# A change to a kernel

A Trainium2 kernel in raw Bass for eight cores. Each change is traced through the code before it is run; then its result is given, and at the end why.

## The inputs

The reference program's inputs, by name, type and shape, before any split over the cores:

~~~text
x: float32 [16, 256, 128]
ctx_512: float32 [16, 1601, 64]
g_xattn: float32 [1]
g_ffn: float32 [1]
L0_xattn_Wk: float32 [128, 128]
L0_xattn_bk: float32 [128]
L0_xattn_Wq: float32 [128, 128]
L0_xattn_bq: float32 [128]
L0_xattn_Wv: float32 [128, 128]
L0_xattn_bv: float32 [128]
L0_xattn_Wck: float32 [64, 128]
L0_xattn_bck: float32 [128]
L0_xattn_Wcq: float32 [128, 128]
L0_xattn_bcq: float32 [128]
L0_xattn_Wcv: float32 [64, 128]
L0_xattn_bcv: float32 [128]
L0_xattn_Wp: float32 [128, 128]
L0_xattn_bp: float32 [128]
L0_ffn_rw1: float32 [128, 512]
L0_ffn_rb1: float32 [512]
L0_ffn_rw2: float32 [512, 8]
L0_ffn_rb2: float32 [8]
L0_ffn_w1: float32 [8, 128, 512]
L0_ffn_b1: float32 [8, 512]
L0_ffn_w2: float32 [8, 512, 128]
L0_ffn_b2: float32 [8, 128]
~~~

## The kernel

This version passes the check below. Parts that the changes do not touch are left out, as marked.

~~~python
from contextlib import ExitStack
import concourse.bass as bass
from concourse import mybir
from concourse.alu_op_type import AluOpType as ALU
F32 = mybir.dt.float32
F32R = mybir.dt.float32r
BF16 = mybir.dt.bfloat16
U32 = mybir.dt.uint32
ACT = mybir.ActivationFunctionType
AX_X = mybir.AxisListType.X
CORES = 8
P = 128
T = 256
C = 128
H = 16
D = C // H
GROUP = 4
GROUPS = H // GROUP
HEAD_ROWS = 4 * D
SHIFT, SHIFT_STEP = 3, 16
HALF = P // 2
HEAD_AT = (0, 2, 1, 3)
VW = D + 1
PAIR = 2
EPS = 1e-5
NEG = -1.0e37
DMA = 16
LEAD = 3
EARLY = 9
WARM_UP = 24
CROSS, SELF = 0, 1
def join_stats(nc, dve, stats, joined, mean, var_eps, joined_1, joined_2, eps_done, count):
    nc.vector.tensor_tensor(joined[:, :, 0:2], stats[:, :, 1:3], stats[:, :, 4:6], ALU.add)
    nc.vector.tensor_tensor(joined[:, :, 2], stats[:, :, 1], stats[:, :, 4], ALU.subtract).then_inc(joined_1, 1)
    dve.wait_ge(joined_1, count)
    nc.vector.tensor_scalar(mean, joined[:, :, 0], 0.5, None, ALU.mult)
    nc.vector.tensor_scalar(joined[:, :, 3], joined[:, :, 1], 1.0 / C, EPS, ALU.mult, ALU.add)
    nc.vector.scalar_tensor_tensor(joined[:, :, 4], joined[:, :, 2], 0.25, joined[:, :, 2], ALU.mult,
                                   ALU.mult).then_inc(joined_2, 1)
    dve.wait_ge(joined_2, count)
    nc.vector.tensor_tensor(var_eps, joined[:, :, 3], joined[:, :, 4], ALU.add).then_inc(eps_done, 1)
def layer(nc, x, ctx_t, w, k_rows, gate_rows, out):
    B = x.shape[0]
    CK, TC = ctx_t.shape[1:]
    NCH = -(-TC // P)
    TAIL = TC - (NCH - 1) * P
    KEYS = T + TC
    KW = T + NCH * P
    STEPS = (NCH - 1) // PAIR + 2
    assert (NCH - 1) % PAIR == 0
    NG = B * GROUPS
    ALL = NG * STEPS
    QUARTERS = 4
    QW = TC // QUARTERS
    LAST_W = TC - (QUARTERS - 1) * QW
    LAST_W += LAST_W % 2
    assert QW % 2 == 0 and LAST_W <= 512
    SCALE = float(D) ** -0.5
    BANKS = 3
    SUB = B * T // P
    E, HID = w["ffn_w"].shape[0], w["rw1"].shape[1]
    M, NE = HID // P, E + 1
    HALVED = 2
    WIDE_FROM = GROUP * (ALL - 10)
    SMALL_BANK = BANKS + 1
    def score_bank(number):
        if number >= WIDE_FROM:
            return (number - WIDE_FROM) % (BANKS + 1)
        s, k = divmod(number, GROUP)
        if k < BANKS:
            return k
        done, d = divmod(s - 1, STEPS)
        small = d in (1, STEPS - LEAD) or (done, d) in ((GROUPS, 2), (GROUPS, 3), (GROUPS + 1, 3), (GROUPS + 1, 4))
        return 0 if small else SMALL_BANK
    def bank_before(number):
        before = number - 1
        while score_bank(before) != score_bank(number):
            before -= 1
        return before
    def hidden_no(e, m, b):
        return b * HALVED * M + e * M + m if e < HALVED else B * HALVED * M + (e - HALVED) * M + m
    def parts_no(e, m, b):
        return b * M + m if e == 1 else B * M + (e - HALVED) * M + m
    UNITS = [("cross", qt, i, kc) for pair in (HEAD_AT[0:2], HEAD_AT[2:4]) for qt in range(2) for kc in range(QUARTERS) for i in pair]
    UNITS += [("self", qt, i, 0) for qt in range(2) for i in (0, 2)]
    NU = len(UNITS)
    FIRST_UNIT_OF = {UNITS.index(("cross", 0, i, 0)): k for k, i in enumerate(HEAD_AT)}
    def half_of(i):
        return slice(i // 2 * HALF, (i // 2 + 1) * HALF)
    UNITS_AHEAD = [5, 3, 4, 5, 4, 5, 5, 5]
    assert len(UNITS_AHEAD) == STEPS and sum(UNITS_AHEAD) == NU
    QSLOTS = 3
    def ahead(s):
        n, pos = divmod(s + LEAD, STEPS)
        if n == 0:
            first, last = (EARLY + (NU - EARLY) * t // (STEPS - LEAD) for t in (s, s + 1))
        else:
            first, last = sum(UNITS_AHEAD[:pos]), sum(UNITS_AHEAD[:pos + 1])
        return n + 1, list(range(first, last))
    with ExitStack() as ctx:
        def sb(name, shape, dt=F32):
            return ctx.enter_context(nc.sbuf_tensor(name, shape, dt))
        def psum(name, shape):
            return ctx.enter_context(nc.psum_tensor(name, shape, F32))
        def sem(name):
            return ctx.enter_context(nc.semaphore(name))
        wc = sb("wc", [P, 2 * C])
        wa = sb("wa", [P, w["wa"].shape[1]])
        wb = sb("wb", [P, w["wb"].shape[1]])
        wq, wk, wcq, bias = wa[:, 0:C], wa[:, C:2 * C], wa[:, 2 * C:3 * C], wa[:, 3 * C:3 * C + 3]
        wv, wp, bv_row, bp_row, gate_in = wb[:, 0:C], wb[:, C:2 * C], wb[:, 2 * C:3 * C], wb[:, 3 * C:4 * C], wb[:, 4 * C:4 * C + 1]
        gate, bp_gated = sb("gate", [P, 1]), sb("bp_gated", [P, C])
        ident_b = sb("ident_b", [P, P], BF16)
# ... lines 114 to 128 left out
        LAST_ROWS = slice(CK - 1, P)
        assert (CK - 1) % 32 == 0
        k_parts = sb("k_parts", [P, 2, KEYS])
        q_parts = sb("q_parts", [P, B, 2, 2, T], F32R)
        kx = sb("kx", [P, GROUPS, KW], F32R)
        KEY_PARTS, QUERY_PARTS = (0, 0, 1), (0, 1, 0)
        q = [sb(f"q{n}", [P, GROUP, 2, T], F32R) for n in range(QSLOTS)]
        v = [sb(f"v{b}", [P, NCH + 2, H, VW]) for b in range(B)]
        max_x, max_s = sb("max_x", [P, GROUP, 2, QUARTERS]), sb("max_s", [P, GROUP, 2])
        neg_max = sb("neg_max", [P, GROUP, 2, 2])
        shift = sb("shift", [P, GROUP * 36], F32R)
        shift_t = sb("shift_t", [P, P], F32R)
        q_rows, head_mask = sb("q_rows", [P, 2, T], F32R), sb("head_mask", [P, GROUP])
        probs = sb("probs", [P, 2, GROUP, PAIR * T])
        y_raw = xn[:, :, :].rearrange("p (s t) c -> p s (t c)", s=2)
        y_rec, y_scaled_sb = sb("y_rec", [P, 4 * GROUP]), sb("y_scaled_sb", [P, 4 * GROUP, D])
        y_tok, y_t = sb("y_tok", [P, B, 2, C]), sb("y_t", [P, T])
        w_raw = ctx_in[:, 0:w["ffn_w"].shape[2]]
        ps_s = psum("ps_s", [P, BANKS, 512])
        ps_a = psum("ps_a", [P, BANKS, 512])
        ps_y = psum("ps_y", [P, 2, T])
        ps_m = psum("ps_m", [P, 512])
        k_flat = k_parts[:, :, :].rearrange("p a n -> p (a n)")
# ... lines 152 to 158 left out
        TR, HW = B * T, M * B * T
        def carve(flat, *widths):
            edges = [sum(widths[:k]) for k in range(len(widths) + 1)]
            assert edges[-1] <= flat.shape[1]
            return [flat[:, a:b] for a, b in zip(edges, edges[1:])]
        def by_m(flat):
            return flat.rearrange("p (m t) -> p m t", t=TR)
# ... lines 166 to 183 left out
        RING_H, RING_O = BANKS, BANKS
# ... lines 185 to 210 left out
        scores_ready, exp_done, pv_done = sem("scores_ready"), sem("exp_done"), sem("pv_done")
# ... lines 212 to 237 left out
        NCK = -(-TC // 512)
        NCV = -(-NCH // 4)
        LATER_COLS = [slice(0, T)] + [slice(T + n * 512, T + min((n + 1) * 512, TC)) for n in range(NCK)]
        LATER_AT = [2, 8, 11, 14, 16]
        assert len(LATER_AT) == len(LATER_COLS)
        CV_BANK = NCV + len(LATER_COLS)
        FIRST_ADDED_AT = [(4, 1), (4, 3), (5, 1)]
        CV_AT = list(range(18, 30))
        ROUTER_STEPS = [ALL - 5, ALL - 4]
        block = ctx.enter_context(nc.Block())
        @block.sync
        def _(sp):
            def load_later_keys(g):
                rows = slice(g * GROUP * D, (g + 1) * GROUP * D)
                for a, part in enumerate(KEY_PARTS):
                    sp.dma_start(kx[a:P:4, g, 0:KEYS].bitcast(F32), k_rows[rows, part, :]).then_inc(kx_in[g], DMA)
            def load_keys(g, cols, done):
                rows = slice(g * GROUP * D, (g + 1) * GROUP * D)
                for a, part in enumerate(KEY_PARTS):
                    if done is kx_in[0] and a == 2 and cols.start == T:
                        sp.wait_ge(ck_lo, NCK)
                    if a == 0:
                        sp.wait_ge(ones_set, g + 1)
                    sp.dma_start(kx[a:P:4, g, cols].bitcast(F32), k_parts[rows, part, cols]).then_inc(done, DMA)
            def load_query_rows(n, kinds, done):
                b, g = divmod(n, GROUPS)
                rows = slice(g * GROUP * D, (g + 1) * GROUP * D)
                for a, part in enumerate(QUERY_PARTS):
                    sp.dma_start(q_rows[a:P:4, kinds, :].bitcast(F32), q_parts[rows, b, part, kinds, :].bitcast(F32)).then_inc(done, DMA)
            def load_queries(n):
                sp.wait_ge(spread_done, n)
                if n == 1:
                    sp.wait_ge(first_spread, GROUP)
                if n == GROUPS:
                    sp.wait_ge(later_lo, 1)
                load_query_rows(n, slice(0, 2), rows_in)
            def store_shift(n):
                sp.wait_ge(shift_t_done, n + 1)
                dst = q[n % QSLOTS][SHIFT:P:SHIFT_STEP, :, :, :].bitcast(F32).rearrange("p i s n -> p (i s n)")
                sp.dma_start(dst, shift_t[:, :].bitcast(F32)).then_inc(shift_in, DMA)
            def load_weights(e):
                if e == 0:
                    sp.wait_ge(ck_ps, B * NCK)
                    sp.wait_ge(cv_ps, B * NCV)
                else:
                    sp.wait_ge(w_split, e)
                src = w["rw1"] if e == 0 else w["ffn_w"][e - 1]
                sp.dma_start(w_raw[:, 0:src.shape[1]], src).then_inc(w_loaded, DMA)
# ... lines 286 to 303 left out
            load_keys(0, slice(0, T), first_own_in)
            load_keys(1, slice(0, KEYS), kx_in[1])
            load_queries(1)
            for n, cols in enumerate(LATER_COLS):
# ... lines 308 to 310 left out
            for g in range(2, GROUPS):
                load_keys(g, slice(0, KEYS), kx_in[g])
            load_queries(2)
            load_weights(0)
            for n in range(1, NG):
                store_shift(n)
                if n == 2:
                    sp.wait_ge(later_k_stored, len(LATER_COLS) * DMA)
                if 2 <= n <= GROUPS + 1:
                    sp.wait_ge(scores_ready, GROUP * STEPS * (n - 1))
                    load_later_keys(n - 2)
                if n + 2 < NG:
                    load_queries(n + 2)
                load_weights(n)
            for e in range(NG, NE):
                load_weights(e)
            sp.wait_ge(gates_t_done, 1)
# ... lines 328 to 338 left out
        def _(pe):
            read_by = {}
            def after_read(bank, reader, count):
                if bank in read_by:
                    pe.wait_ge(*read_by[bank])
                read_by[bank] = (reader, count)
            def score_bank_free(s, k):
                number = GROUP * s + k
                if number < BANKS:
                    pe.wait_ge(*read_by["s", number])
                elif score_bank(number) == SMALL_BANK:
                    after_read("m", exp_done, number + 1)
                elif number == WIDE_FROM + BANKS:
                    pe.wait_ge(unit_reduced, NU * NG)
                else:
                    pe.wait_ge(exp_done, bank_before(number) + 1)
            def scores(s, first):
                n, d = divmod(s, STEPS)
                g, pair = n % GROUPS, HEAD_AT[first:first + 2]
                for k in (first, first + 1):
                    score_bank_free(s, k)
                if d == 0 and first == 0:
                    if n < GROUPS:
                        pe.wait_ge(pads_set, 1)
                    pe.wait_ge(shift_in, (n + 1) * DMA)
                out = [score_banks[score_bank(GROUP * s + k)] for k in (first, first + 1)]
                q_k = [q[n % QSLOTS][half_of(i), i, :, :] for i in pair]
                k_k = [kx[half_of(i), g, :] for i in pair]
                if d < STEPS - 2:
                    for c in range(PAIR):
                        k0 = T + (PAIR * d + c) * P
                        for j in range(2):
                            mm = pe.matmul(out[j][:, c * T:(c + 1) * T], k_k[j][:, k0:k0 + P], q_k[j][:, CROSS, :], start=True, stop=True)
                            if c == PAIR - 1:
                                mm.then_inc(scores_ready, 1)
                else:
                    own, at = (0, T) if d == STEPS - 2 else (1, 0)
                    if own == 0:
                        for j in range(2):
                            pe.matmul(out[j][:, 0:T], k_k[j][:, KW - P:KW], q_k[j][:, CROSS, :], start=True, stop=True)
                    for j in range(2):
                        pe.matmul(out[j][:, at:at + T - own * P], k_k[j][:, own * P:(own + 1) * P], q_k[j][:, SELF, own * P:T],
                                  start=True, stop=True).then_inc(scores_ready, 1)
            def unit(n, u):
                b, g = divmod(n, GROUPS)
                number = NU * n + u
                if n == 0:
                    if u == 0:
                        pe.wait_ge(kx_in[0], 3 * DMA)
                    if u in FIRST_UNIT_OF:
                        pe.wait_ge(first_spread, FIRST_UNIT_OF[u] + 1)
                    if u == NU - GROUP:
                        pe.wait_ge(first_own_in, 3 * DMA)
                        pe.wait_ge(spread_done, 1)
                        pe.wait_ge(mask_set, 1)
                elif u == 0:
                    pe.wait_ge(kx_in[g], (b + 1) * 3 * DMA)
                    pe.wait_ge(spread_done, n + 1)
                if number < BANKS:
                    pe.wait_ge(*read_by["a", number])
                else:
                    pe.wait_ge(unit_reduced, number - BANKS + 1)
                kind, qt, i, kc = UNITS[u]
                out, q_n = ps_a[:, number % BANKS, :], q[n % QSLOTS]
                if kind == "cross":
                    width, k0 = (QW, T + kc * QW) if kc < QUARTERS - 1 else (LAST_W, KEYS - LAST_W)
                    mm = pe.matmul(out[:, 0:width], q_n[half_of(i), i, CROSS, qt * P:(qt + 1) * P], kx[half_of(i), g, k0:k0 + width],
                                   start=True, stop=True)
                else:
                    own = slice(qt * P, (qt + 1) * P)
                    both = out.rearrange("p (h n) -> p h n", n=T)
                    pe.matmul(both[:, :, own], ident_b[:, :], mask_q[:, :].unsqueeze(1).broadcast_to([P, 2, P]),
                              start=True, stop=False, skip_group_check=True)
                    for h in range(2):
                        mm = pe.matmul(both[:, h, 0:(qt + 1) * P], q_n[half_of(i), i + h, SELF, own], kx[half_of(i), g, 0:(qt + 1) * P],
                                       start=False, stop=(h == 1), skip_group_check=True)
                mm.then_inc(unit_ready, 1)
            def pv(s):
                n, d = divmod(s, STEPS)
                b, g = divmod(n, GROUPS)
                if d == 0:
                    if n > 0:
                        pe.wait_ge(y_copied, n)
                    else:
                        pe.wait_ge(y_zeroed, 1)
                        pe.wait_ge(v_ones_set, 1)
                    if g == 0:
                        pe.wait_ge(cv_done, (b + 1) * NCV)
                        pe.wait_ge(v_done, 1)
                if d < STEPS - 2:
                    pe.wait_ge(exp_done, GROUP * (s + 1))
                else:
                    pe.wait_ge(probs_masked, 2 * n + d - (STEPS - 2) + 1)
                for c in range(PAIR if d < STEPS - 1 else 1):
                    t = PAIR * d + c
                    for i in range(GROUP):
                        p_i, v_i, y_i = probs[:, s % 2, i, :], v[b][:, t, GROUP * g + i, :], ps_y[32 * i:32 * i + VW, :, :]
                        if t < NCH:
                            keys = P if t < NCH - 1 else TAIL
                            mm = pe.matmul(y_i[:, CROSS, :], v_i[0:keys, :], p_i[0:keys, c * T:(c + 1) * T],
                                           start=(t == 0), stop=(t == NCH - 1))
                        elif t == NCH:
                            mm = pe.matmul(y_i[:, SELF, :], v_i, p_i[:, T:2 * T], start=True, stop=False)
                        else:
                            mm = pe.matmul(y_i[:, SELF, P:T], v_i, p_i[:, 0:P], start=False, stop=True)
                mm.then_inc(pv_done, 1)
            def shift_job(n):
                pe.wait_ge(shift_lo, n + 1)
                after_read("m", shift_t_done, n + 1)
                pe.transpose(ps_m[:, 0:P], shift[:, 0:P].bitcast(F32),
                             ident[:, :]).then_inc(shift_ps, 1)
            def turn_y(n):
                pe.wait_ge(y_copied, n + 1)
                after_read("m", y_scaled, n + 1)
                for st in range(2):
                    for t in range(2):
                        at = (2 * st + t) * P
                        mm = pe.transpose(ps_m[:, at:at + P], y_raw[:, st, t * P:(t + 1) * P], ident[:, :])
                mm.then_inc(y_turned, 1)
            def turn_heads(b):
                pe.wait_ge(y_added, GROUPS * (b + 1))
                after_read("m", x1_done, b + 1)
                for t in range(2):
                    mm = pe.transpose(ps_m[:, t * P:(t + 1) * P], y_tok[:, b, t, :], ident[:, :])
                mm.then_inc(yt_ps, 1)
            def project(b):
                pe.wait_ge(yt_done, b + 1)
                for t in range(2):
                    mm = pe.matmul(ps_m[:, T + t * C:T + (t + 1) * C], y_t[:, t * P:(t + 1) * P], wp, start=True, stop=True)
                mm.then_inc(out_ps, 1)
            def ck_job(b, n, name, bank):
                after_read(name, *((ck_lo, n + 1) if b == 0 else (later_hi, n + 2)))
                k0, k1 = n * 512, min((n + 1) * 512, TC)
                pe.matmul(bank[:, 0:k1 - k0], wc[:, 0:C], ctx_in[:, k0:k1], start=True, stop=True).then_inc(ck_ps, 1)
            def cv_chunk(b, ch, name, bank):
                n, at = divmod(ch, 4)
                if at == 0:
                    after_read(name, cv_done, b * NCV + n + 1)
                keys = P if ch < NCH - 1 else TAIL
                mm = pe.matmul(bank[0:keys, at * C:(at + 1) * C], ctx_in[:, ch * P:ch * P + keys],
                               wc[:, C:2 * C], start=True, stop=True)
                if at == 3 or ch == NCH - 1:
                    mm.then_inc(cv_ps, 1)
            def qk_job(b, name, bank):
                after_read(name, *((qk_lo, 1) if b == 0 else (later_hi, 1)))
                tokens = xn_t[:, b * T:(b + 1) * T]
                pe.matmul(bank[:, 0:T], wq, tokens, start=True, stop=True)
                pe.matmul(bank[:, T:2 * T], wk, tokens, start=True, stop=True).then_inc(qk_ps, 1)
            def turn_rows(b):
                pe.wait_ge(rows_n_done, b + 1)
                after_read("m", x_lo_done, b + 1)
                for t in range(2):
                    mm = pe.transpose(ps_m[:, t * P:(t + 1) * P], rows_n[:, 2 * b + t, :], ident[:, :])
                mm.then_inc(turned, 1)
            def up(e, m, b=0):
                n = hidden_no(e, m, b)
                if n < RING_H - 1:
                    pe.wait_ge(unit_reduced, NU * NG)
                elif n == RING_H - 1:
                    pe.wait_ge(exp_done, GROUP * ALL)
                else:
                    pe.wait_ge(silu_done, n - RING_H + 1)
                if e < HALVED and m == 0:
                    pe.wait_ge(x_hi_done, b + 1)
                if b == 0 and m == 0:
                    pe.wait_ge(w_split, e + 1)
                cols = slice(m * P, (m + 1) * P)
                rows = slice(b * T, (b + 1) * T) if e < HALVED else slice(0, TR)
                bank = ps_h[:, (n + 1) % RING_H, 0:rows.stop - rows.start]
                pe.matmul(bank, up_hi[:, e, cols], x_hi[:, rows], start=True, stop=False)
                pe.matmul(bank, up_lo[:, e, cols], x_hi[:, rows], start=False, stop=False)
                if e < HALVED and m == 0:
                    pe.wait_ge(x_lo_done, b + 1)
                pe.matmul(bank, up_hi[:, e, cols], x_lo[:, rows], start=False, stop=True).then_inc(up_ready, 1)
            def router_down(b, t):
                if b == 0 and t == 0:
                    pe.wait_ge(fb_in, DMA)
                    pe.wait_ge(y_copied, NG)
                if t == 0:
                    pe.wait_ge(silu_done, hidden_no(0, M - 1, b) + 1)
                t += 2 * b
                for m in range(M):
                    mm = pe.matmul(ps_t[:, t * E:(t + 1) * E], hid[0][:, m, t * P:(t + 1) * P],
                                   rw2_sb[:, m, :], start=(m == 0), stop=(m == M - 1))
                if t % 2 == 1:
                    mm.then_inc(logits_ps, 1)
            def down(e, m, b=0):
                pe.wait_ge(hid_hi_done, parts_no(e, m, b) + 1)
                if m == 0:
                    if e > RING_O:
                        pe.wait_ge(weighed_done, e - RING_O)
                    elif e == 1:
                        pe.wait_ge(exp_done, GROUP * ALL)
                rows = slice(b * T, (b + 1) * T) if e < HALVED else slice(0, TR)
                bank, hs = ps_o[:, (e - 1) % RING_O, rows], e % 2
# ... lines 534 to 539 left out
            def transpose_gates():
                pe.wait_ge(gates_done, 1)
                for t in range(SUB):
                    mm = pe.transpose(ps_t[0:E, t * P:(t + 1) * P], gates[:, t, :], ident[:, :])
                mm.then_inc(gates_ps, 1)
            def turn_sum():
                pe.wait_ge(added, E - 2)
                for t in range(SUB):
                    rows = slice(t * P, (t + 1) * P)
                    mm = pe.transpose(ps_t[:, rows], acc[:, rows], ident[:, :])
                mm.then_inc(sum_ps, 1)
            def turn_last():
                after_read("m", y_done, 1)
                for b in range(B):
                    pe.wait_ge(last_weighed, b + 1)
                    for t in range(2 * b, 2 * b + 2):
                        rows = slice(t * P, (t + 1) * P)
                        mm = pe.transpose(last_banks[b][:, (t - 2 * b) * P:(t - 2 * b + 1) * P], weighed[:, E % 2, rows], ident[:, :])
                    mm.then_inc(ffn_out_ps, 1)
            s_bank = [(("s", n), ps_s[:, n, :]) for n in range(BANKS)]
            a_bank = [(("a", n), ps_a[:, n, :]) for n in range(BANKS)]
            pe.wait_ge(idents_zero, 3)
            for _ in range(WARM_UP):
                pe.matmul(ps_m[:, :], mask_q[:, :], mask_q[:, :].unsqueeze(1).broadcast_to([P, 4, P]), start=True, stop=True)
            pe.wait_ge(idents_set, 2)
            pe.wait_ge(xn_done, 1)
# ... lines 566 to 571 left out
            after_read(a_bank[1][0], cq_lo, 1)
            pe.matmul(a_bank[1][1], wcq, xn_t[:, :], start=True, stop=True).then_inc(cq_ps, 1)
            pe.wait_ge(wc_in, DMA)
            pe.wait_ge(ctx_loaded[0], DMA)
            for n in range(NCK):
                ck_job(0, n, *(s_bank + a_bank)[n])
            qk_job(0, *a_bank[2])
            for ch in range(NCH):
                cv_chunk(0, ch, *s_bank[ch // 4 % BANKS])
            pe.wait_ge(wb_in, DMA)
            after_read("m", v_done, 1)
            for t in range(SUB):
                mm = pe.matmul(ps_m[:, t * C:(t + 1) * C], xn_t[:, t * P:(t + 1) * P], wv, start=True, stop=True)
            mm.then_inc(v_ps, 1)
            for u in range(NU):
                unit(0, u)
                if u == LATER_AT[0]:
                    qk_job(1, *s_bank[NCV % BANKS])
                elif u in LATER_AT:
                    if u == LATER_AT[1]:
                        pe.wait_ge(ctx_loaded[1], DMA)
                    n = LATER_AT.index(u)
                    ck_job(1, n - 1, *s_bank[(NCV + n) % BANKS])
                if u in CV_AT:
                    ch = CV_AT.index(u)
                    cv_chunk(1, ch, *s_bank[(CV_BANK + ch // 4) % BANKS])
            shift_job(0)
            for u in range(EARLY - GROUP):
                unit(1, u)
                for ch in range(len(CV_AT), NCH) if u == 2 else ():
                    cv_chunk(1, ch, *s_bank[(CV_BANK + ch // 4) % BANKS])
            for k in range(GROUP):
                unit(1, EARLY - GROUP + k)
                if k % 2 == 1:
                    scores(0, k - 1)
            for s in range(ALL):
                n, units = ahead(s)
                done, d = divmod(s, STEPS)
                for k in range(GROUP):
                    if n < NG:
                        for u in units[k:k + 1]:
                            unit(n, u)
                    if k == GROUP - 1 and d == 1 and done > 0:
                        turn_y(done - 1)
                    if s + 1 < ALL and k % 2 == 1:
                        scores(s + 1, k - 1)
                if n < NG:
                    for u in units[GROUP:]:
                        unit(n, u)
                if d == STEPS - LEAD and done + 1 < NG:
                    shift_job(done + 1)
                if done == GROUPS and d == 2:
                    turn_heads(0)
                if done == GROUPS and d == 3:
                    project(0)
                if done == GROUPS + 1 and d == 3:
                    turn_rows(0)
                if s in ROUTER_STEPS:
                    up(0, ROUTER_STEPS.index(s))
                pv(s)
            up(0, RING_H - 1)
            turn_y(NG - 1)
            up(0, RING_H)
            up(1, 0)
            turn_heads(B - 1)
            up(1, 1)
            project(B - 1)
            up(1, 2)
            up(1, 3)
            router_down(0, 0)
            router_down(0, 1)
            down(1, 0)
            down(1, 1)
            turn_rows(1)
            down(1, 2)
            down(1, 3)
            for e in range(HALVED):
                for m in range(M):
                    up(e, m, 1)
            for t in range(2):
                router_down(1, t)
            for e in range(HALVED, NE):
                for m in range(M):
                    if e < E:
                        up(e, m)
                    elif m < M - 1:
                        for n in (0, 1) if m == 0 else (m + 1,):
                            up(e, n)
# ... lines 660 to 667 left out
        def _(act):
            def exp(s, k):
                number, i, d = GROUP * s + k, HEAD_AT[k], s % STEPS
                if k == 0 and s >= 2:
                    act.wait_ge(pv_done, s - 1)
                act.wait_ge(scores_ready, number + 1)
                n = PAIR * T if d < STEPS - 1 else P
                act.activation(probs[:, s % 2, i, 0:n], score_banks[score_bank(number)][:, 0:n], ACT.Exp, scale=SCALE).then_inc(exp_done, 1)
            def copy_y(n):
                act.wait_ge(pv_done, STEPS * (n + 1))
                if n >= 1:
                    act.wait_ge(y_turned, n)
                act.activation(y_raw[:, :, :], ps_y[:, :, :], ACT.Copy).then_inc(y_copied, 1)
            def copy_heads(b):
                act.wait_ge(yt_ps, b + 1)
                if b > 0:
                    act.wait_ge(out_ps, b)
                act.activation(y_t[:, :], ps_m[:, 0:T], ACT.Copy).then_inc(yt_done, 1)
            def shift_rows(n):
                act.wait_ge(shift_ps, n + 1)
                if n > 0:
                    act.wait_ge(shift_in, n * DMA)
                act.activation(shift_t[:, :], ps_m[:, 0:P], ACT.Copy).then_inc(shift_t_done, 1)
            def ck(n, bank):
                act.wait_ge(ck_ps, n + 1)
                k0, k1 = n * 512, min((n + 1) * 512, TC)
                act.activation(k_parts[:, 0, T + k0:T + k1].bitcast(F32R), bank[:, 0:k1 - k0], ACT.Copy).then_inc(ck_hi, 1)
            def cv(b, n, bank):
                act.wait_ge(cv_ps, b * NCV + n + 1)
                full = min(4 * n + 4, NCH - 1) - 4 * n
                a = None
                if full > 0:
                    a = act.activation(v[b][:, 4 * n:4 * n + full, :, 0:D],
                                       bank[:, 0:full * C].rearrange("p (a h d) -> p a h d", h=H, d=D), ACT.Copy)
                if 4 * n + 4 >= NCH:
                    a = act.activation(v[b][0:TAIL, NCH - 1, :, 0:D],
                                       bank[0:TAIL, full * C:(full + 1) * C].rearrange("p (h d) -> p h d", d=D), ACT.Copy)
                a.then_inc(cv_done, 1)
            def later_qk(bank):
                act.wait_ge(qk_ps, 2)
                act.activation(later_q, bank[:, 0:T], ACT.Identity, bias=bias[:, 0:1])
                act.activation(q_parts[:, 1, 0, SELF, :], bank[:, 0:T], ACT.Identity, bias=bias[:, 0:1])
                act.activation(later_k[:, 1, 0:T], bank[:, T:2 * T], ACT.Identity, bias=bias[:, 1:2])
                act.activation(later_k[:, 0, 0:T].bitcast(F32R), bank[:, T:2 * T], ACT.Identity, bias=bias[:, 1:2]
                               ).then_inc(later_hi, 1)
            def later_ck(n, bank):
                act.wait_ge(ck_ps, NCK + n)
                cols = LATER_COLS[n]
                act.activation(later_k[:, 1, cols], bank[:, 0:cols.stop - cols.start], ACT.Copy)
                act.activation(later_k[:, 0, cols].bitcast(F32R), bank[:, 0:cols.stop - cols.start], ACT.Copy).then_inc(later_hi, 1)
            def qk(bank):
                act.wait_ge(qk_ps, 1)
                act.activation(q_parts[:, 0, 0, SELF, :], bank[:, 0:T], ACT.Identity, bias=bias[:, 0:1])
                act.activation(k_parts[:, 0, 0:T].bitcast(F32R), bank[:, T:2 * T], ACT.Identity, bias=bias[:, 1:2]).then_inc(qk_hi, 1)
            def rows_hi(b):
                act.wait_ge(turned, b + 1)
                act.activation(x_hi[:, b * T:(b + 1) * T], ps_m[:, 0:T], ACT.Copy).then_inc(x_hi_done, 1)
            def rows_of(e, b):
                return slice(b * T, (b + 1) * T) if e < HALVED else slice(0, TR)
            def silu(e, m, b=0):
                n, rows = hidden_no(e, m, b), rows_of(e, b)
                act.wait_ge(up_ready, n + 1)
                if m == 0 and e == 2:
                    act.wait_ge(logits_ps, B)
                elif m == 0 and e > 2:
                    act.wait_ge(down_ready, e - 2)
                act.activation(hid[e % 2][:, m, rows], ps_h[:, (n + 1) % RING_H, 0:rows.stop - rows.start],
                               ACT.Silu, bias=up_b[:, e, m:m + 1]).then_inc(silu_done, 1)
            def hidden_hi(e, m, b=0):
                rows = rows_of(e, b)
                act.wait_ge(silu_done, hidden_no(e, m, b) + 1)
                act.activation(hid_hi[e % 2][:, m, rows], hid[e % 2][:, m, rows], ACT.Copy).then_inc(hid_hi_done, 1)
            def copy_gates_t():
                act.wait_ge(gates_ps, 1)
                act.activation(gates_t, ps_t[0:E, :], ACT.Copy).then_inc(gates_t_done, 1)
# ... lines 743 to 808 left out
        def _(dve):
            def reduce_unit(n, u):
                number = NU * n + u
                dve.wait_ge(unit_ready, number + 1)
                kind, qt, i, kc = UNITS[u]
                src = ps_a[:, number % BANKS, :]
                if kind == "cross":
                    out, src = max_x[:, i, qt, kc:kc + 1], src[:, 0:QW if kc < QUARTERS - 1 else LAST_W]
                else:
                    out, src = max_s[:, i:i + 2, qt], src.rearrange("p (h n) -> p h n", n=T)[:, :, 0:(qt + 1) * P]
                nc.vector.tensor_reduce(out, src, AX_X, ALU.max).then_inc(unit_reduced, 1)
            def shift_parts(n):
# ... lines 821 to 823 left out
                nc.vector.tensor_reduce(neg_max[:, :, CROSS, :], max_x[:, :, :, :], AX_X, ALU.max, negate=True)
                nc.vector.tensor_scalar(neg_max[:, :, SELF, :], max_s[:, :, :], -1.0, None, ALU.mult).then_inc(neg_done, 1)
                dve.wait_ge(neg_done, n + 1)
                flat = neg_max[:, :, :, :].rearrange("p i s t -> p i (s t)")
# ... lines 828 to 834 left out
            def scale_y(n):
                b, g = divmod(n, GROUPS)
                dve.wait_ge(y_turned, n + 1)
                turned = ps_m[:, :].rearrange("p (a r) -> p a r", r=32)
                nc.vector.reciprocal(y_rec[:, :], turned[:, :, D]).then_inc(y_rec_done, 1)
                dve.wait_ge(y_rec_done, n + 1)
                nc.vector.tensor_tensor(y_scaled_sb[:, :, :], turned[:, :, 0:D],
                                        y_rec[:, :].unsqueeze(2).broadcast_to([P, 4 * GROUP, D]), ALU.mult).then_inc(y_scaled, 1)
                dve.wait_ge(y_scaled, n + 1)
                halves = y_scaled_sb[:, :, :].rearrange("p (s t i) d -> p s t (i d)", s=2, t=2)
                nc.vector.tensor_tensor(y_tok[:, b, :, g * GROUP * D:(g + 1) * GROUP * D], halves[:, CROSS, :, :],
                                        halves[:, SELF, :, :], ALU.add).then_inc(y_added, 1)
            def residual(b):
                dve.wait_ge(out_ps, b + 1)
                dve.wait_ge(x_plus_set, 1)
                nc.vector.scalar_tensor_tensor(x_new[:, 2 * b:2 * b + 2, :], ps_m[:, T:2 * T].rearrange("p (t c) -> p t c", c=C),
                                               gate[:, 0:1], x_in[:, 2 * b:2 * b + 2, :], ALU.mult, ALU.add
                                               ).then_inc(x1_done, 1)
            def norm_rows(b):
                tiles = slice(2 * b, 2 * b + 2)
                dve.wait_ge(x1_done, b + 1)
                for t in range(2 * b, 2 * b + 2):
                    a = nc.vector.bn_stats(stats[:, t, :], x_new[:, t, :])
                a.then_inc(rows_stats_done, 1)
                dve.wait_ge(rows_stats_done, b + 1)
                join_stats(nc, dve, stats[:, tiles, :], joined[:, tiles, :], mean[:, tiles], var_eps[:, tiles],
                           rows_joined_1, rows_joined_2, rows_eps_done, b + 1)
            def scale_rows(b):
                dve.wait_ge(rows_rstd_done, b + 1)
                for g in range(GROUPS):
                    dve.wait_ge(kx_in[g], 3 * DMA)
                for t in range(2 * b, 2 * b + 2):
                    a = nc.vector.tensor_scalar(rows_n[:, t, :], x_new[:, t, :], mean[:, t:t + 1], rstd[:, t:t + 1],
                                                ALU.subtract, ALU.mult)
                a.then_inc(rows_n_done, 1)
            def rows_lo(b):
                dve.wait_ge(x_hi_done, b + 1)
                cols = slice(b * T, (b + 1) * T)
                nc.vector.tensor_tensor(x_lo[:, cols], ps_m[:, 0:T], x_hi[:, cols].bitcast(F32), ALU.subtract
                                        ).then_inc(x_lo_done, 1)
            def hidden_lo(e, m, b=0):
                rows = slice(b * T, (b + 1) * T) if e < HALVED else slice(0, TR)
                dve.wait_ge(hid_hi_done, parts_no(e, m, b) + 1)
                hs = e % 2
                nc.vector.tensor_tensor(hid_lo[hs][:, m, rows], hid[hs][:, m, rows], hid_hi[hs][:, m, rows].bitcast(F32),
                                        ALU.subtract).then_inc(hid_lo_done, 1)
            def weigh_expert(e):
                dve.wait_ge(down_ready, e)
                dve.wait_ge(spread_in[(e - 1) // 2], DMA)
                if e > 3:
                    dve.wait_ge(added, e - 3)
                nc.vector.scalar_tensor_tensor(acc if e == 1 else weighed[:, e % 2, :], ps_o[:, (e - 1) % RING_O, :],
                                               b2_cols[:, e - 1:e], spread[(e - 1) // 2][:, (e - 1) % 2, :], ALU.add, ALU.mult
                                               ).then_inc(weighed_done, 1)
            def weigh_last(b):
                rows = slice(b * T, (b + 1) * T)
                dve.wait_ge(down_ready, E)
                dve.wait_ge(spread_in[(E - 1) // 2], DMA)
                dve.wait_ge(added, E - 3)
                nc.vector.scalar_tensor_tensor(weighed[:, E % 2, rows], ps_o[:, (E - 1) % RING_O, rows], b2_cols[:, E - 1:E],
                                               spread[(E - 1) // 2][:, (E - 1) % 2, rows], ALU.add, ALU.mult).then_inc(last_weighed, 1)
# ... lines 896 to 910 left out
            def probabilities():
                dve.wait_ge(at_done, 1)
                nc.vector.tensor_copy(best_no[:, :, :], best_at[:, :, 0:2]).then_inc(pick_done, 1)
                dve.wait_ge(tanh_done, 1)
                nc.vector.tensor_scalar(prob[:, 0, :], half_tanh, 0.5, 0.5, ALU.mult, ALU.add)
                nc.vector.tensor_scalar(prob[:, 1, :], half_tanh, -0.5, 0.5, ALU.mult, ALU.add).then_inc(prob_done, 1)
            def pick_expert(k):
                dve.wait_ge(pick_done, 1)
                dve.wait_ge(prob_done, 1)
                for t in range(SUB):
                    a = nc.vector.tensor_scalar(pick[:, k, t, :], expert_no[:, :], best_no[:, t, k:k + 1],
                                                prob[:, k, t:t + 1], ALU.is_equal, ALU.mult)
                a.then_inc(picked, 1)
            def add_gates():
                dve.wait_ge(picked, 2)
                nc.vector.tensor_tensor(gates[:, :, :], pick[:, 0, :, :], pick[:, 1, :, :], ALU.add).then_inc(gates_done, 1)
            def add_sum():
                dve.wait_ge(sum_ps, 1)
                nc.vector.scalar_tensor_tensor(y, ps_t.rearrange("p (t c) -> p t c", c=C),
                                               ffn_gate[:, 0:1], x_new[:, :, :], ALU.mult, ALU.add).then_inc(sum_added, 1)
            def finish(b):
                tiles = slice(2 * b, 2 * b + 2)
                dve.wait_ge(ffn_out_ps, b + 1)
                dve.wait_ge(sum_added, 1)
                nc.vector.scalar_tensor_tensor(y[:, tiles, :], last_banks[b][:, 0:T].rearrange("p (t c) -> p t c", c=C),
                                               ffn_gate[:, 0:1], y[:, tiles, :], ALU.mult, ALU.add).then_inc(y_done, 1)
            def lo_part(out_lo, hi, src, bias_col):
                return nc.vector.scalar_tensor_tensor(out_lo, src, bias_col, hi, ALU.add, ALU.subtract)
            def ck(n, bank):
                dve.wait_ge(ck_hi, n + 1)
                k0, k1 = n * 512, min((n + 1) * 512, TC)
                nc.vector.tensor_tensor(k_parts[:, 1, T + k0:T + k1].bitcast(F32R), bank[:, 0:k1 - k0],
                                        k_parts[:, 0, T + k0:T + k1], ALU.subtract).then_inc(ck_lo, 1)
            def qk(bank):
                dve.wait_ge(qk_hi, 1)
                lo_part(q_parts[:, 0, 1, SELF, :], q_parts[:, 0, 0, SELF, :].bitcast(F32), bank[:, 0:T], bias[:, 0:1])
                lo_part(k_parts[:, 1, 0:T].bitcast(F32R), k_parts[:, 0, 0:T], bank[:, T:2 * T], bias[:, 1:2]).then_inc(qk_lo, 1)
            s_bank, a_bank = [ps_s[:, n, :] for n in range(BANKS)], [ps_a[:, n, :] for n in range(BANKS)]
            nc.vector.memset(wc[LAST_ROWS, :], 0.0).then_inc(rows_zeroed, 1)
            nc.vector.memset(ctx_in[LAST_ROWS, :], 0.0).then_inc(rows_zeroed, 1)
            nc.vector.memset(ps_y[:, :, :], 0.0).then_inc(y_zeroed, 1)
            nc.vector.memset(q_rows[:, :, :].bitcast(F32), 0.0).then_inc(q_rows_zeroed, 1)
            nc.vector.memset(shift[:, :].bitcast(F32), 0.0).then_inc(shift_zeroed, 1)
# ... lines 954 to 1044 left out
        def _(pool):
# ... lines 1046 to 1058 left out
            nc.gpsimd.affine_select(out=head_mask[:, :], in_=head_mask[:, :], compare_op=ALU.is_ge, fill=0.0, base=HEAD_ROWS - 1,
                                    pattern=[[HEAD_ROWS, GROUP]], channel_multiplier=-1).then_inc(head_mask_set, 1)
            nc.gpsimd.memset(kx[:, 0, 0:KEYS].bitcast(F32), 1.0).then_inc(ones_set, 1)
            pool.wait_ge(half_set, 1)
            pool.wait_ge(eps_done, 1)
            nc.gpsimd.tensor_tensor(rstd[:, :], var_eps[:, :], minus_half[:, :], ALU.pow).then_inc(rstd_done, 1)
            pool.wait_ge(ck_ps, 1)
            nc.gpsimd.affine_select(out=mask_q[:, :], in_=mask_q[:, :], compare_op=ALU.is_ge, fill=NEG, base=0,
                                    pattern=[[-1, P]], channel_multiplier=1).then_inc(mask_set, 1)
            nc.gpsimd.memset(kx[:, :, KEYS:KW].bitcast(F32), 0.0).then_inc(pads_set, 1)
            for g in range(1, GROUPS):
                nc.gpsimd.memset(kx[:, g, 0:KEYS].bitcast(F32), 1.0).then_inc(ones_set, 1)
            pool.wait_ge(ones_set, GROUPS)
            for b in range(B):
# ... lines 1073 to 1081 left out
            def spread_queries(n):
                if n == 0:
                    pool.wait_ge(own_rows_in, 3 * DMA)
                else:
                    pool.wait_ge(rows_in, 3 * n * DMA)
                if n >= QSLOTS:
                    pool.wait_ge(scores_ready, GROUP * STEPS * (n - QSLOTS + 1))
                kinds = slice(SELF if n == 0 else CROSS, SELF + 1)
                for i in range(GROUP):
                    a = nc.gpsimd.tensor_scalar(q[n % QSLOTS][:, i, kinds, :], q_rows[:, kinds, :].bitcast(F32),
                                                head_mask[:, i:i + 1], None, ALU.mult)
                a.then_inc(spread_done, 1)
            def mask_probs(n):
                for own in range(2):
                    s = STEPS * n + STEPS - 2 + own
                    pool.wait_ge(exp_done, GROUP * (s + 1))
                    at = T * (1 - own)
                    tile = probs[:, s % 2, :, at:at + P]
                    nc.gpsimd.affine_select(out=tile, in_=tile, compare_op=ALU.is_ge, fill=0.0, base=0,
                                            pattern=[[0, GROUP], [1, P]], channel_multiplier=-1).then_inc(probs_masked, 1)
# ... lines 1102 to 1115 left out
            def rows_rstd(b):
                pool.wait_ge(rows_eps_done, b + 1)
                tiles = slice(2 * b, 2 * b + 2)
                nc.gpsimd.tensor_tensor(rstd[:, tiles], var_eps[:, tiles], minus_half[:, tiles], ALU.pow).then_inc(rows_rstd_done, 1)
# ... lines 1120 to 1146 left out
def build(nc, a, out):
    B = a["x"].shape[0]
    gate_rows = nc.dram_tensor("gate_rows", [a["ffn_w"].shape[0], B * T], F32, kind="Internal").ap()
    k_rows = nc.dram_tensor("k_rows", [C, 2, T + a["ctx_t"].shape[2]], F32, kind="Internal").ap()
    layer(nc, a["x"], a["ctx_t"], {n: a[n] for n in ("wc", "wa", "wb", "rw1", "ffn_w", "fb")}, k_rows, gate_rows,
          out.rearrange("b t c -> (b t) c"))
def kernel(**inputs):
# ... lines 1154 to 1159 left out
    def rows(v):
        return np.repeat(v.reshape(1, -1), P, 0)
    def by_partition(v):
        return v.reshape(-1, P).T
# ... lines 1164 to 1182 left out
    aps = {n[3:]: nc.dram_tensor(n, v.shape, _mybir.dt.from_np(v.dtype), kind="ExternalInput").ap()
           for n, v in in_maps[0].items()}
    out = nc.dram_tensor("out", aps["x"].shape, _mybir.dt.from_np(x.dtype), kind="ExternalOutput").ap()
# ... lines 1186 to 1189 left out
~~~

## The check

Each version is built for the chip and then run in the instruction-level simulator with its race detector on. The run must end, and the outputs must be finite and agree with the reference within bounds. A version can fail by a data race, a semaphore race, a deadlock, NaN or inf, wrong values, a read of memory that it has not written, or a refusal by the build. The simulator fills memory that was never written with NaN and refuses most reads of bytes that still belong to an earlier tile. The race detector takes semaphore waits and drains, with what follows from them, as order. Queue order serves between TensorE's matmuls and transposes, except in the row-tile case below; on another engine it does not order a compute instruction's write after an earlier compute instruction's read, whatever the distance. It also counts as data races, when nothing orders them, two engines on one PSUM bank and 32-partition quadrant, reads included; two matmuls from different row tiles of one tiling mode into one bank and quadrant; and two Pool instructions in which different Q7 cores both read or both write the same 16 partitions, the cores being counted from each operand's start partition. A wait on an engine's compute instruction covers its earlier compute instructions. Most reads of SBUF or PSUM bytes last written under another tensor's name are refused, padding included.

## Change 1, to the kernel above

~~~diff
--- before.py
+++ after.py
@@ -85,8 +85,10 @@
     UNITS += [("self", qt, i, 0) for qt in range(2) for i in (0, 2)]
     NU = len(UNITS)
     FIRST_UNIT_OF = {UNITS.index(("cross", 0, i, 0)): k for k, i in enumerate(HEAD_AT)}
-    def half_of(i):
-        return slice(i // 2 * HALF, (i // 2 + 1) * HALF)
+    def unit_rows(n, i):
+        return slice(0, P) if n == 0 else slice(i // 2 * HALF, (i // 2 + 1) * HALF)
+    def score_rows(n, i):
+        return slice(0, P) if n == NG - 1 else slice(i // 2 * HALF, (i // 2 + 1) * HALF)
     UNITS_AHEAD = [5, 3, 4, 5, 4, 5, 5, 5]
     assert len(UNITS_AHEAD) == STEPS and sum(UNITS_AHEAD) == NU
     QSLOTS = 3
@@ -362,8 +364,8 @@
                         pe.wait_ge(pads_set, 1)
                     pe.wait_ge(shift_in, (n + 1) * DMA)
                 out = [score_banks[score_bank(GROUP * s + k)] for k in (first, first + 1)]
-                q_k = [q[n % QSLOTS][half_of(i), i, :, :] for i in pair]
-                k_k = [kx[half_of(i), g, :] for i in pair]
+                q_k = [q[n % QSLOTS][score_rows(n, i), i, :, :] for i in pair]
+                k_k = [kx[score_rows(n, i), g, :] for i in pair]
                 if d < STEPS - 2:
                     for c in range(PAIR):
                         k0 = T + (PAIR * d + c) * P
@@ -399,10 +401,10 @@
                 else:
                     pe.wait_ge(unit_reduced, number - BANKS + 1)
                 kind, qt, i, kc = UNITS[u]
-                out, q_n = ps_a[:, number % BANKS, :], q[n % QSLOTS]
+                rows, out, q_n = unit_rows(n, i), ps_a[:, number % BANKS, :], q[n % QSLOTS]
                 if kind == "cross":
                     width, k0 = (QW, T + kc * QW) if kc < QUARTERS - 1 else (LAST_W, KEYS - LAST_W)
-                    mm = pe.matmul(out[:, 0:width], q_n[half_of(i), i, CROSS, qt * P:(qt + 1) * P], kx[half_of(i), g, k0:k0 + width],
+                    mm = pe.matmul(out[:, 0:width], q_n[rows, i, CROSS, qt * P:(qt + 1) * P], kx[rows, g, k0:k0 + width],
                                    start=True, stop=True)
                 else:
                     own = slice(qt * P, (qt + 1) * P)
@@ -410,13 +412,13 @@
                     pe.matmul(both[:, :, own], ident_b[:, :], mask_q[:, :].unsqueeze(1).broadcast_to([P, 2, P]),
                               start=True, stop=False, skip_group_check=True)
                     for h in range(2):
-                        mm = pe.matmul(both[:, h, 0:(qt + 1) * P], q_n[half_of(i), i + h, SELF, own], kx[half_of(i), g, 0:(qt + 1) * P],
+                        mm = pe.matmul(both[:, h, 0:(qt + 1) * P], q_n[rows, i + h, SELF, own], kx[rows, g, 0:(qt + 1) * P],
                                        start=False, stop=(h == 1), skip_group_check=True)
                 mm.then_inc(unit_ready, 1)
-            def pv(s):
+            def pv(s, c):
                 n, d = divmod(s, STEPS)
                 b, g = divmod(n, GROUPS)
-                if d == 0:
+                if d == 0 and c == 0:
                     if n > 0:
                         pe.wait_ge(y_copied, n)
                     else:
@@ -425,23 +427,25 @@
                     if g == 0:
                         pe.wait_ge(cv_done, (b + 1) * NCV)
                         pe.wait_ge(v_done, 1)
-                if d < STEPS - 2:
+                if c == 0 and d < STEPS - 2:
                     pe.wait_ge(exp_done, GROUP * (s + 1))
-                else:
+                elif c == 0:
                     pe.wait_ge(probs_masked, 2 * n + d - (STEPS - 2) + 1)
-                for c in range(PAIR if d < STEPS - 1 else 1):
-                    t = PAIR * d + c
-                    for i in range(GROUP):
-                        p_i, v_i, y_i = probs[:, s % 2, i, :], v[b][:, t, GROUP * g + i, :], ps_y[32 * i:32 * i + VW, :, :]
-                        if t < NCH:
-                            keys = P if t < NCH - 1 else TAIL
-                            mm = pe.matmul(y_i[:, CROSS, :], v_i[0:keys, :], p_i[0:keys, c * T:(c + 1) * T],
-                                           start=(t == 0), stop=(t == NCH - 1))
-                        elif t == NCH:
-                            mm = pe.matmul(y_i[:, SELF, :], v_i, p_i[:, T:2 * T], start=True, stop=False)
-                        else:
-                            mm = pe.matmul(y_i[:, SELF, P:T], v_i, p_i[:, 0:P], start=False, stop=True)
-                mm.then_inc(pv_done, 1)
+                if c == 1 and d == STEPS - 1:
+                    return
+                t = PAIR * d + c
+                for i in range(GROUP):
+                    p_i, v_i, y_i = probs[:, s % 2, i, :], v[b][:, t, GROUP * g + i, :], ps_y[32 * i:32 * i + VW, :, :]
+                    if t < NCH:
+                        keys = P if t < NCH - 1 else TAIL
+                        mm = pe.matmul(y_i[:, CROSS, :], v_i[0:keys, :], p_i[0:keys, c * T:(c + 1) * T],
+                                       start=(t == 0), stop=(t == NCH - 1))
+                    elif t == NCH:
+                        mm = pe.matmul(y_i[:, SELF, :], v_i, p_i[:, T:2 * T], start=True, stop=False)
+                    else:
+                        mm = pe.matmul(y_i[:, SELF, P:T], v_i, p_i[:, 0:P], start=False, stop=True)
+                if c == 1 or d == STEPS - 1:
+                    mm.then_inc(pv_done, 1)
             def shift_job(n):
                 pe.wait_ge(shift_lo, n + 1)
                 after_read("m", shift_t_done, n + 1)
@@ -607,17 +611,22 @@
             for s in range(ALL):
                 n, units = ahead(s)
                 done, d = divmod(s, STEPS)
-                for k in range(GROUP):
-                    if n < NG:
-                        for u in units[k:k + 1]:
-                            unit(n, u)
-                    if k == GROUP - 1 and d == 1 and done > 0:
-                        turn_y(done - 1)
-                    if s + 1 < ALL and k % 2 == 1:
-                        scores(s + 1, k - 1)
-                if n < NG:
-                    for u in units[GROUP:]:
-                        unit(n, u)
+                units = units if n < NG else []
+                for u in units[0:1]:
+                    unit(n, u)
+                if s + 1 < ALL:
+                    scores(s + 1, 0)
+                for u in units[1:2]:
+                    unit(n, u)
+                pv(s, 0)
+                for u in units[2:3]:
+                    unit(n, u)
+                if d == 1 and done > 0:
+                    turn_y(done - 1)
+                if s + 1 < ALL:
+                    scores(s + 1, 2)
+                for u in units[3:4]:
+                    unit(n, u)
                 if d == STEPS - LEAD and done + 1 < NG:
                     shift_job(done + 1)
                 if done == GROUPS and d == 2:
@@ -628,7 +637,9 @@
                     turn_rows(0)
                 if s in ROUTER_STEPS:
                     up(0, ROUTER_STEPS.index(s))
-                pv(s)
+                pv(s, 1)
+                for u in units[GROUP:]:
+                    unit(n, u)
             up(0, RING_H - 1)
             turn_y(NG - 1)
             up(0, RING_H)
~~~

### Trace

1. The diff, hunk by hunk.
- `half_of` goes; `unit_rows(n, i)` gives all 128 partitions for block 0, `score_rows(n, i)` gives all 128 for block `NG - 1`; otherwise the old 64-row half. It touches operands `q` and `kx`.
- `scores` and `unit` take those rows; outputs stay in the score banks and `ps_a`.
- `pv(s)` becomes `pv(s, c)`: waits at `c == 0`, one `t` per call, `pv_done` incremented on the last call. It touches `probs`, `v`, `ps_y`.
- The step loop: unit 0, scores 0, unit 1, `pv(s, 0)`, unit 2, `turn_y`, scores 2, unit 3, the `ps_m` jobs, `pv(s, 1)`, units 4 and up.

2. Values with 128 rows. Does the other half add anything? Head i owns rows 32i to 32i+31. `spread_queries` multiplies by `head_mask[:, i:i + 1]`, so other heads' rows of `q` are 0 across all partitions. The exception is `store_shift`, which writes rows 3, 19, ..., 115 for every head. It sends 16 rows of `shift_t` to each of these 8 partitions. `shift` is zeroed once and is `GROUP * 36` wide: a stride of 36 per head is 32 + 4, so head i's values would land in column groups 2i and 2i+1, partitions 32i+3 and 32i+19. The writing lines of `shift_parts` are left out; the width fits this diagonal placement, with zeros elsewhere. Zeros times finite `kx` add nothing.

3. Are those extra rows written? `kx[:, 0, 0:KEYS]` and the other groups are memset to 1.0 over all partitions, then rows a = 0, 1, 2 are loaded; the pads are memset over all partitions. `q_rows` is memset over all partitions, and the row class a = 3 keeps 0. Block 0's CROSS spread, counted by `first_spread`, is in left-out lines; Pool's printed SELF spread writes `q[...][:, i, kinds, :]` whole. Unit waits on `kx_in[0]`, `first_spread`, `first_own_in` and `spread_done` are not restricted to a half. No unwritten row appears in the printed lines.

4. Row tiles. Could a 128-row matmul meet a 64-row one in one bank? `unit` waits `unit_reduced >= number - BANKS + 1`, so the prior user of a `ps_a` bank has been read by Vector. Score banks wait for the bank's previous reader, mostly by `exp_done`, reached only after `scores_ready`. Within a pair, heads (0, 2) or (1, 3) go to separate banks, and each bank sees one half. Block 7 has only full-row scores and block 0 only full-row units, so the mixture shrinks. Closed.

5. `pv` counts. With `LATER_AT` and the eight-entry `UNITS_AHEAD`, `STEPS` is 8, so `NCH` is 13. For d = 0 to 5, t is 2d and 2d+1, with `pv_done` on c = 1. For d = 6: t = 12 (last CROSS, stop) at c = 0, t = 13 (SELF start) at c = 1. For d = 7: t = 14 at c = 0 with the increment; c = 1 returns before touching anything. One increment per s remains, on the last matmul. `exp(s, 0)` waits `pv_done >= s - 1`, hence `pv(s-2)` entire, so the `probs` slot is protected. The order of starts into the `ps_y` bank is unchanged; matmuls interposed write other banks.

6. Does `pv(s, 0)` before `scores(s + 1, 2)` block ACT? It needs `exp_done >= 4(s+1)`. Scores of s are all issued in iteration s-1 and exps of s need only `pv(s-2)`. At s = 0 both score pairs precede the loop. Where `copy_y` stands matters at d = 0: `pv(8, 0)` waits `y_copied >= 1`, while scores (9, k = 2, 3) now come afterwards. ACT's `copy_y(0)` must stand before `exp(9, 2)`. Its own need is `pv_done >= 8`, met in iteration 7. The ACT loop is left out; a deadlock would need the copy placed after three exps of the following step, which nothing printed indicates.

7. Pool: `pv(8n+6, 0)` waits `probs_masked >= 2n+1`, whose mask needs `exp_done` of step 8n+6 only. Could Pool be held in `spread_queries(n+3)`, which waits `scores_ready >= 32(n+1)`, including scores (8n+7, 2) issued after this `pv`? Only if that spread precedes `mask_probs(n)`. SP loads rows for n+3 after `store_shift(n+1)`, near step 8n+5, and the block's units start at 8n+13, so the natural place is after the mask. The order is left out.

8. `units[GROUP:]` now follow `shift_job`, `turn_heads` and `turn_rows`. At d = 5, five units of the next block are due, so unit 4 comes after `shift_job(done + 1)`, which waits `shift_lo`. Must Vector reduce unit 4 before `shift_parts`? `max_x` has one buffer, `reduce_unit` of the next block overwrites it, and `shift_parts(n)` reads `max_x[:, :, :, :]`. So the whole-block reduction precedes any reduction of the next block, whose units begin at d = 5. The block's last units are issued at d = 4. The single buffer of `max_x` closes this.

9. `turn_heads(0)` at s = 34 waits `y_added >= 4`. In other blocks the small-bank scores at d = 2 already waited for `y_scaled` before unit 4, so `scale_y` stands earlier in Vector's order if it is uniform. In the new order those scores precede unit 3 as well; a `scale_y` after the d = 1 reductions satisfies both. `turn_y` itself now precedes unit 3 of d = 1 and waits no reduction, so it is only earlier for Vector.

10. `turn_rows(0)` at s = 43 waits `rows_n_done` before unit 4 of that step. `residual(0)` can run from s = 35, eight steps earlier. Vector's placement of `scale_rows(0)` is left out; placed after all reductions of step 43 it would stall. No printed line puts it there.

11. `ps_m` order. The sequence of `after_read("m", ...)` calls is `turn_y`, scores 2, `shift_job`, heads, rows: the same as before. At d = 5 the k = 3 score takes bank 0 and waits `exp(s+1, 0)`, so `shift_job` already followed all exps of s; adding `pv(s, 0)` before it creates no new ACT need there. The wide banks: `number == WIDE_FROM + BANKS` is scores (54, 2), issued in iteration 53, and the last units are issued in iteration 52, before its `unit_reduced >= NU * NG` wait. Closed.

12. Legality: operands of 128 partitions with F32R and up to 512 columns match the array. `NG`, `P` and `HALF` exist before use. No printed use of `half_of` remains.

13. Weighing: no certain fault appears. The riskiest new order is `pv(s, 0)` and the `ps_m` jobs ahead of scores and units, a possible deadlock through left-out ACT, Vector or Pool order. The strongest such case, `shift_job` before unit 4, is closed by the single `max_x` buffer. The riskiest new access is the full-row read of `q`, closed by the head mask and the zeroed `shift`. The forecast is a pass, with deadlock as the alternative.

Verdict before the run: it passes the check (chance of passing: 77 in 100).

### Result

The version passed the check. It also gave the right result on a Trainium2 chip.

## Why change 1 passed

A near version deadlocked:

~~~text
DeadlockException: Deadlock detected!
simulate(): machine quiescent with 29 timeline(s) still parked — deadlock:
  core 0 I-180: parked on SemWait { wait: SyncWait { sync_type: semaphore, id: 161, ant_name: Some("shift_t_done"), wait_mode: sem_ge_imm, wait_value: Some(8), wait_reg: None }, receive_overhead_ns: 0 }
  core 0 I-2130: parked on SemWait { wait: SyncWait { sync_type: semaphore, id: 156, ant_name: Some("unit_reduced"), wait_mode: sem_ge_imm, wait_value: Some(288), wait_reg: None }, receive_overhead_ns: 29 }
[cut]
~~~

From that version to this one:

~~~diff
--- before.py
+++ after.py
@@ -639,5 +639,5 @@
                     up(0, ROUTER_STEPS.index(s))
                 pv(s, 1)
-                for u in units[4:5]:
+                for u in units[GROUP:]:
                     unit(n, u)
             up(0, RING_H - 1)
~~~

The place most easily broken is the tail of the step loop. Four call sites issue `units[0:1]` to `units[3:4]`, so the rest must come from `for u in units[GROUP:]`. Steady blocks have at most five units a step, but block 1 follows `EARLY + (NU - EARLY) * t // (STEPS - LEAD)`, here 9 + 27t // 5. That gives 5, 5, 6, 5 and 6 units for s = 0 to 4.

The near version's `units[4:5]` drops the sixth at s = 2 and s = 4: block 1's units 24 and 35. `unit_ready` then ends at 286, not `NU * NG` = 288. Each later unit waits for `number - BANKS + 1`, which the lag of two still meets, so nothing stops early.

Then `scores(54, 2)` in iteration 53 waits for `unit_reduced` 288. This is likely I-2130. `shift_job(7)` stands behind it, so `store_shift(7)` never sees `shift_t_done` 8; that is likely I-180. `units[GROUP:]` issues all 36 units per block, so all 288 can be reduced.

The rule is the code's: a wait for a total needs every increment issued. The wider rows add only masked or zeroed partitions. The pass on the chip was observed for this version; the near version on a chip is not run.

The trace in hindsight. The forecast was right, but the sixth unit was never counted. Step 1 records "units 4 and up", and step 8 counts only the five due at d = 5; block 1 has six at s = 2 and s = 4.

Step 11 is false at s = 53 in "At d = 5 the k = 3 score takes bank 0": number 219 is wide and takes bank 3, and scores of step 54 wait for at most `exp_done` 215. Its conclusion, "no new ACT need there", still holds for another reason. Number 215 was the last to take the small bank, so `after_read("m", ...)` in `shift_job(7)` itself waits for `exp_done` 216, the count that `pv(53, 0)` waits for.

Steps 2, 3, 6, 7, 9 and 10 rested partly on left-out lines; the passing run settles their doubts about shift placement, first spread and engine order for this version.

To carry over. When a loop over work items is split into fixed slices between other calls, count the items of every trip, start-up trips included, and check that the last slice is open-ended or long enough for any wait on the total.
